# A change to a kernel

A Trainium2 kernel in raw Bass. Each change is traced through the code before it is run; then its result is given, and at the end why.

## The inputs

From the reference program:

~~~python
kernel_name = 'mk_seq_postln_d4_jaxref_r8_2ce64b'
~~~

The reference program's inputs, by name, type and shape:

~~~text
L0_attn_query: float32 [1, 2048, 128]
L0_attn_Wq: float32 [128, 128]
L0_attn_bq: float32 [128]
L0_attn_Wk: float32 [128, 128]
L0_attn_bk: float32 [128]
L0_attn_Wv: float32 [128, 128]
L0_attn_bv: float32 [128]
L0_attn_Wo: float32 [128, 128]
L0_attn_bo: float32 [128]
L0_ffn_router_w: float32 [8, 128]
L0_ffn_router_b: float32 [8]
L0_ffn_w1: float32 [8, 1024, 128]
L0_ffn_b1: float32 [8, 1024]
L0_ffn_w2: float32 [8, 128, 512]
L0_ffn_b2: float32 [8, 128]
L1_attn_Wq: float32 [128, 128]
L1_attn_bq: float32 [128]
L1_attn_Wk: float32 [128, 128]
L1_attn_bk: float32 [128]
L1_attn_Wv: float32 [128, 128]
L1_attn_bv: float32 [128]
L1_attn_Wo: float32 [128, 128]
L1_attn_bo: float32 [128]
L1_attn_decay_param: float32 []
L1_ffn_w1_w: float32 [512, 128]
L1_ffn_w1_s: float32 [512]
L1_ffn_w2_w: float32 [512, 128]
L1_ffn_w2_s: float32 [512]
L1_ffn_h1_w: float32 [512, 512]
L1_ffn_h1_s: float32 [512]
L1_ffn_h2_w: float32 [512, 512]
L1_ffn_h2_s: float32 [512]
L1_ffn_w3_w: float32 [128, 512]
L1_ffn_w3_s: float32 [128]
L2_attn_W_in: float32 [128, 256]
L2_attn_conv_x_w: float32 [4, 1, 128]
L2_attn_conv_x_b: float32 [128]
L2_attn_conv_z_w: float32 [4, 1, 128]
L2_attn_conv_z_b: float32 [128]
L2_attn_W_xdbl: float32 [128, 96]
L2_attn_W_dt: float32 [64, 128]
L2_attn_inv_dt: float32 [128]
L2_attn_D: float32 [128]
L2_attn_W_out: float32 [256, 128]
L2_attn_b_out: float32 [128]
L2_ffn_wqkv: float32 [2, 128, 1536]
L2_ffn_q_scale: float32 [2, 64]
L2_ffn_k_scale: float32 [2, 64]
L2_ffn_wo: float32 [2, 512, 128]
L2_ffn_ln_g: float32 [2, 128]
L2_ffn_ln_b: float32 [2, 128]
L2_ffn_w1: float32 [2, 128, 682]
L2_ffn_b1: float32 [2, 682]
L2_ffn_w2: float32 [2, 341, 128]
L2_ffn_b2: float32 [2, 128]
L3_attn_scaling: float32 [64]
L3_attn_qkv_w: float32 [1536, 128]
L3_attn_qkv_b: float32 [1536]
L3_attn_o_w: float32 [128, 1024]
L3_attn_o_b: float32 [128]
L3_ffn_w1_w: float32 [512, 128]
L3_ffn_w1_s: float32 [512]
L3_ffn_w2_w: float32 [512, 128]
L3_ffn_w2_s: float32 [512]
L3_ffn_h1_w: float32 [512, 512]
L3_ffn_h1_s: float32 [512]
L3_ffn_h2_w: float32 [512, 512]
L3_ffn_h2_s: float32 [512]
L3_ffn_w3_w: float32 [128, 512]
L3_ffn_w3_s: float32 [128]
~~~

## The kernel

This version passes the check below. Parts that the changes do not touch are left out, as marked.

~~~python
from contextlib import ExitStack
import numpy as np
import concourse.bass as bass
from concourse import mybir
F32 = mybir.dt.float32
BF16 = mybir.dt.bfloat16
F16 = mybir.dt.float16
I32 = mybir.dt.int32
U32 = mybir.dt.uint32
ALU = mybir.AluOpType
ACT = mybir.ActivationFunctionType
AX = mybir.AxisListType
# ... lines 13 to 36 left out
class Signal:
    def __init__(self, sem, base):
        self.sem, self.base = sem, base
    def __call__(self, n):
        return self.sem, self.base + n
class Core:
    NWK = 21700
    def __init__(self, nc, ctx, A):
        def sb(name, shape, dt=F32):
            return ctx.enter_context(nc.sbuf_tensor(name, shape, dt))
        self.nc, self.ctx, self.A = nc, ctx, A
        self.X = sb("X", [P, NT, P])
        self.XT = sb("XT", [P, T + 1])
        self.CB = sb("CB", [P, NC])
        self.CBB = sb("CBB", [P, NBC], BF16)
        self.W0 = sb("W0", [P, 12288])
        self.W1 = sb("W1", [P, 5632])
        self.W2 = sb("W2", [P, 1512])
        self.WK = sb("WK", [P, self.NWK])
        self.WO2 = sb("WO2", [P, 256])
        self.XB = sb("XB", [P, 4, P])
        self.ST = sb("ST", [P, 4, 4, 6])
        self.MV = sb("MV", [P, 4, 4, 2])
        self.NR = sb("NR", [P, 3, 256])
        self.SX = sb("SX", [P, 32])
        self.PS = ctx.enter_context(nc.psum_tensor("PS", [P, 8, 512], F32))
        self.eye = self.CB[:, OFF["ident"][0]:OFF["ident"][0] + 128]
        self.x_keep = nc.dram_tensor("x_keep", (P, T), F32, kind="Internal").ap()
        self.sems, self.raised, self.retired = {}, {}, []
    def counter(self, name, n):
        if name not in self.sems:
            if self.retired:
                self.sems[name], self.raised[name] = self.retired.pop()
            else:
                self.sems[name], self.raised[name] = self.ctx.enter_context(self.nc.semaphore("s_" + name)), 0
        base = self.raised[name]
        self.raised[name] = base + n
        return Signal(self.sems[name], base)
# ... lines 75 to 77 left out
    def c(self, name, a=0, b=None, p0=0, p1=P):
        o, w = OFF[name]
        return self.CB[p0:p1, o + a:o + (w if b is None else b)]
# ... lines 81 to 83 left out
    def wk(self, off, n):
        assert off + n <= self.NWK, (off, n)
        return self.WK[:, off:off + n]
    def bank(self, b, n=512, p0=0, p1=P):
        return self.PS[p0:p1, b, 0:n]
def four(ap):
    return ap.rearrange("p (t f) -> p t f", t=4)
class Barrier:
    def __init__(self, k):
        self.end = k.counter("stage_end", 4)
# ... lines 94 to 96 left out
class Loads:
    def __init__(self, k):
        self.k = k
        names = ("cb", "x", "w2", "cb2", "cbb", "wout", "f1w", "l2w", "l3w", "f3w")
        self.cb, self.x, self.w2, self.cb2, self.cbb, self.wout, self.f1w, self.l2w, self.l3w, self.f3w = (
            k.counter("ld_" + n, 16) for n in names)
        self.moe = [k.counter("ld_expert%d" % x, 32) for x in range(8)]
# ... lines 104 to 118 left out
        e.dma_start(k.W1[:, :], A["f1w"]).then_inc(self.f1w.sem, 16)
# ... lines 120 to 126 left out
        e.dma_start(k.W0[:, 6228:11860], A["f3w"]).then_inc(self.f3w.sem, 16)
# ... lines 128 to 131 left out
class Transpose:
    def __init__(self, k, rows, banks=(0, 1)):
        self.k, self.rows, self.banks = k, rows, banks
        self.done = k.counter("x_transposed", 4)
        self.even = k.counter("xt_even", 2)
        self.odd = k.counter("xt_odd", 2)
# ... lines 138 to 162 left out
class ShiftedTranspose:
    def __init__(self, k):
        self.k = k
        self.done = k.counter("x_transposed", 4)
        self.lower = k.counter("xt_even", 4)
        self.upper = k.counter("xt_odd", 4)
# ... lines 169 to 203 left out
class LayerNorm:
    STEPS = 13
    def __init__(self, k, group=4):
        self.k, self.group = k, group
        self.added = k.counter("ln_added", NB)
        self.stats = k.counter("ln_stats", 8 * NB)
        self.step = k.counter("ln_steps", self.STEPS * NB // group)
        self.even = k.counter("x_even_rows", 8)
        self.odd = k.counter("x_odd_rows", 8)
# ... lines 213 to 255 left out
    def scales(self, b0):
        nr, n = self.k.NR, 4 * self.group
        return nr[:, 2, 4 * b0:4 * b0 + n], nr[:, 2, 16 + 4 * b0:16 + 4 * b0 + n], nr[:, 2, 32 + 4 * b0:32 + 4 * b0 + n]
def four4(ap):
    return ap.rearrange("p (s j) -> p s j", j=4)
class L0Attention:
    BIAS, MAX, SHIFT, VBIAS = range(1, 5)
    SUM, INV, KN, QN = range(1, 5)
    def __init__(self, k, ld):
        self.k, self.ld = k, ld
        wk = k.wk
        self.wqkv, self.wo = k.W2[:, 0:384], k.W2[:, 384:512]
        tiles = lambda ap: ap.rearrange("p (t f) -> p t f", t=NT)
        self.Q, self.K, self.V = tiles(wk(0, 2048)), tiles(wk(2048, 2048)), tiles(wk(4096, NT * 129))
        o = 4096 + NT * 129
        self.TMP = [wk(o + i * 512, 512) for i in range(2)]
        o += 1024
        self.K4 = [four(wk(o + i * 512, 512)) for i in range(2)]
        o += 1024
        self.R = four(wk(o, 576))
        o += 576
        self.QT, self.CQT = wk(o, 2048), wk(o + 2048, 2048)
        o += 4096
        self.NUM = [wk(o + i * 288, 288) for i in range(3)]
        o += 864
        self.AO = tiles(wk(o, 2048))
        o += 2048
        self.SM = [wk(o + i * 64, 64) for i in range(2)]
        self.AT = self.QT
        self.xt = Transpose(k, self.x_loaded)
        self.ones = k.counter("v_ones", 1)
        self.biased = k.counter("x_biased", 1)
        self.proj = k.counter("l0_qkv", 16)
        self.soft = k.counter("l0_shifted", 64)
        self.exps = k.counter("l0_exp", 16)
        self.norm = k.counter("l0_normed", 64)
        self.comp = k.counter("l0_complement", 16)
        self.scaled = k.counter("l0_k_scaled", 16)
        self.kv = k.counter("l0_kv", 16)
        self.r = k.counter("l0_r", 8)
        self.qtr = k.counter("l0_q_transposed", 4)
        self.qt = k.counter("l0_qt", 4)
        self.cqt = k.counter("l0_cqt", 4)
        self.num = k.counter("l0_numerators", 32)
        self.sine = k.counter("l0_sine_part", 32)
        self.cosine = k.counter("l0_cosine_part", 32)
        self.quot = k.counter("l0_quotient", 48)
        self.ao = k.counter("l0_ao", 16)
        self.aotr = k.counter("l0_ao_transposed", 4)
        self.at = k.counter("l0_at", 4)
        self.out = k.counter("l0_out", 4)
        self.ln = LayerNorm(k)
# ... lines 308 to 312 left out
        k, PS = self.k, self.k.PS
# ... lines 314 to 370 left out
        k, PS, c = self.k, self.k.PS, self.k.c
# ... lines 372 to 404 left out
    def dve(self, e):
        k, PS, c = self.k, self.k.PS, self.k.c
# ... lines 407 to 445 left out
        for t in range(NT + 1):
            if t < NT:
                nb = self.NUM[t % 3]
                for i in range(2):
                    n, half = 2 * t + i, nb[:, 144 * i:144 * i + 144]
                    e.wait_ge(*self.sine(n + 1))
                    e.scalar_tensor_tensor(out=half, in0=PS[:, 2 + n % 4, 144:288], scalar=c("cos", t, t + 1), in1=half, op0=ALU.mult, op1=ALU.add).then_inc(self.cosine.sem)
# ... lines 453 to 481 left out
class Experts:
    def __init__(self, k, ld, rows):
        self.k, self.ld = k, ld
        wk = k.wk
# ... lines 486 to 490 left out
        self.S1 = [wk(16384 + i * 512, 512) for i in range(3)]
        self.HF = [wk(17920 + i * 512, 512) for i in range(3)]
        self.HP = [wk(19456 + i * 512, 512).bitcast(F16).rearrange("p (s n) -> p s n", s=2) for i in range(4)]
# ... lines 494 to 501 left out
        self.GT = k.XT
        self.router = k.W2[:, 512:520]
        self.rows = rows
# ... lines 505 to 509 left out
        self.wl = k.counter("moe_w_low", 64)
# ... lines 511 to 520 left out
        self.silu = k.counter("moe_silu", 128)
        self.gated = k.counter("moe_gated", 128)
# ... lines 523 to 528 left out
        self.ln = LayerNorm(k)
# ... lines 530 to 532 left out
    def w_parts(self, x, part):
        W0 = self.k.W0
        for src, o, n in ((W0[:, x * 1024:(x + 1) * 1024], 0, 256), (W0[:, 8192 + x * 512:8192 + (x + 1) * 512], 1024, 128)):
            yield src[:, part * n:(part + 1) * n], slice(o + part * n, o + (part + 1) * n)
    def pe(self, e):
        k, PS = self.k, self.k.PS
# ... lines 539 to 552 left out
        def first(i):
            b, x, kb = self.job(i)
            s_ = slice(b * 512, (b + 1) * 512)
            if i < 32 and not kb:
                e.wait_ge(*self.wl(8 * x + 8))
            if not i:
                e.wait_ge(*self.xl(4))
            for half in range(2):
                bk, o = (i % 2, kb * 128) if not half else (2 + i % 3, 512 + kb * 128)
                if not half and i >= 2:
                    e.wait_ge(*self.silu(i - 1))
                if half and i >= 3:
                    e.wait_ge(*self.hid(i - 2))
                e.matmul(k.bank(bk), self.WH[x][:, o:o + 128], self.XH[:, s_], start=True, stop=False)
                e.matmul(k.bank(bk), self.WL[x][:, o:o + 128], self.XH[:, s_], start=False, stop=False)
                e.matmul(k.bank(bk), self.WH[x][:, o:o + 128], self.XL[:, s_], start=False, stop=True).then_inc(self.up.sem)
# ... lines 569 to 617 left out
    def act(self, e):
# ... lines 619 to 621 left out
        for b in range(NB):
            s_ = slice(b * 512, (b + 1) * 512)
            e.wait_ge(*self.xtr(b + 1))
            e.activation(k.XT[:, s_], k.bank(b % 2), ACT.Copy)
            e.activation(self.XH[:, s_], k.bank(b % 2), ACT.Copy).then_inc(self.xh.sem)
        def w_high(x, part):
            if not part:
                e.wait_ge(*self.ld.moe[x](32))
            for src, q in self.w_parts(x, part):
                e.activation(self.WH[x][:, q], src, ACT.Copy, scale=64.0).then_inc(self.wh.sem)
# ... lines 632 to 635 left out
        for b in range(NB):
            s_ = slice(b * 512, (b + 1) * 512)
            e.wait_ge(*self.gtr(2 * b + 1))
            e.activation(self.GT[0:8, s_], k.bank(6, p1=8), ACT.Copy).then_inc(self.gt.sem)
            e.wait_ge(*self.gtr(2 * b + 2))
            e.activation(self.G3[0:96, s_], k.bank(7, p1=96), ACT.Copy).then_inc(self.gt.sem)
        for i in range(128 + 3):
            if i < 128:
                b, x, kb = self.job(i)
                if not kb:
                    n = i // 4
                    if n >= 2:
                        e.wait_ge(*self.gated(4 * (n - 1)))
                    e.wait_ge(*self.gbc(n + 1))
                    e.activation(self.GS[n % 2], k.bank(5), ACT.Copy).then_inc(self.gs.sem)
# ... lines 651 to 653 left out
                e.activation(self.S1[i % 3], k.bank(i % 2), ACT.Silu, bias=c("mb1", x * 8 + kb, x * 8 + kb + 1), scale=1.0 / 64).then_inc(self.silu.sem)
            if 1 <= i < 129:
# ... lines 656 to 659 left out
                e.activation(self.HP[j % 4][:, 0, :], self.HF[j % 3], ACT.Copy).then_inc(self.hh.sem)
            if i < 28:
                w_high(i // 4 + 1, i % 4)
            if i >= 3:
                b, x, kb = self.job(i - 3)
                if x == 7 and kb == 3:
# ... lines 666 to 668 left out
                    e.activation(k.XB[:, :, :].rearrange("p t f -> p (t f)"), k.bank(6 + b % 2), ACT.Copy, scale=1.0 / 512).then_inc(self.out.sem)
                    self.ln.act(e, b)
    def dve(self, e):
        k, PS, c = self.k, self.k.PS, self.k.c
        self.begin.meet(e)
        e.wait_ge(*self.ld.cb2(16))
        for b in range(NB):
            s_ = slice(b * 512, (b + 1) * 512)
            e.wait_ge(*self.xh(b + 1))
            e.tensor_tensor(self.XL[:, s_], k.bank(b % 2), self.XH[:, s_], ALU.subtract).then_inc(self.xl.sem)
        def w_low(x, part):
            for n, (src, q) in enumerate(self.w_parts(x, part)):
                e.wait_ge(*self.wh(8 * x + 2 * part + n + 1))
                e.scalar_tensor_tensor(out=self.WL[x][:, q], in0=src, scalar=64.0, in1=self.WH[x][:, q], op0=ALU.mult, op1=ALU.subtract).then_inc(self.wl.sem)
# ... lines 683 to 687 left out
        for i in range(128 + 3):
            if 2 <= i < 130:
                j = i - 2
                hb = self.HP[j % 4]
                e.wait_ge(*self.hh(j + 1))
                e.tensor_tensor(hb[:, 1, :], self.HF[j % 3], hb[:, 0, :], ALU.subtract).then_inc(self.hl.sem)
            if 1 <= i < 129:
# ... lines 695 to 697 left out
                e.wait_ge(*self.gated(j + 1))
                e.scalar_tensor_tensor(out=self.HF[j % 3], in0=k.bank(2 + j % 3), scalar=self.MB1[:, x * 8 + 4 + kb:x * 8 + 5 + kb], in1=self.S1[j % 3], op0=ALU.add, op1=ALU.mult).then_inc(self.hid.sem)
# ... lines 700 to 706 left out
    def gates(self, e):
        k, PS, c, top = self.k, self.k.PS, self.k.c, self.top
# ... lines 709 to 718 left out
        e.tensor_tensor(GW[:, 0, :], M8[:, :, 1], M8[:, :, 0], ALU.subtract).then_inc(top.sem)
# ... lines 720 to 739 left out
        e.tensor_tensor(RG, G, GP[:, :, 0:8], ALU.subtract).then_inc(top.sem)
# ... lines 741 to 743 left out
        e.tensor_tensor(RG, RG, GP[:, :, 32:40], ALU.subtract).then_inc(top.sem)
        e.wait_ge(*top(45))
        e.tensor_copy(GP[:, :, 64:72], RG).then_inc(top.sem)
    def pool(self, e):
        self.begin.meet(e)
        e.memset(self.GP, 0.0).then_inc(self.zero.sem)
        for i in range(128):
            s1 = self.S1[i % 3]
            if i % 4 == 0:
                e.wait_ge(*self.gs(i // 4 + 1))
            e.wait_ge(*self.silu(i + 1))
            e.tensor_tensor(s1, s1, self.GS[i // 4 % 2], ALU.mult).then_inc(self.gated.sem)
class DecayAttention:
# ... lines 757 to 759 left out
    def __init__(self, k, ld, rows):
        self.k, self.ld = k, ld
        wk = k.wk
        tiles = lambda ap: ap.rearrange("p (t f) -> p t f", t=NT)
        self.w = k.W2[:, 520:1032]
        self.QT, self.KT = wk(0, 2048), wk(2048, 2048)
        self.K, self.V = tiles(wk(4096, 2048)), tiles(wk(6144, 2048))
        self.DT, self.QDT = wk(8192, 128), wk(8320, 2048)
        self.DROW, self.SC = wk(10368, 128), wk(10496, 16)
        self.OT = wk(10896, 2048)
        self.TM = [wk(12944 + i * 512, 512) for i in range(4)]
        self.MS = tiles(wk(14992, 2048))
        self.PT = [wk(17040 + i * 512, 512) for i in range(2)]
        self.xt = Transpose(k, rows)
        self.begin = Barrier(k)
        self.biased = k.counter("x_biased", 1)
        self.dec = k.counter("l1_decay_scalars", 7)
        self.dexp = k.counter("l1_decay_exp", 6)
        self.proj = k.counter("l1_qk", 8)
        self.qk = k.counter("l1_qk_steps", 20)
        self.kexp = k.counter("l1_k_exp", 4)
        self.kvp = k.counter("l1_kv", 8)
        self.kvs = k.counter("l1_kv_steps", 24)
        self.kvexp = k.counter("l1_kv_exp", 8)
        self.kk = k.counter("l1_k_rows", 16)
        self.prod = k.counter("l1_products", 8)
        self.state = k.counter("l1_state", 15)
        self.score = k.counter("l1_scores", 4)
        self.prob = k.counter("l1_decayed", 4)
        self.outs = k.counter("l1_outputs", 4)
        self.ot = k.counter("l1_ot", 4)
        self.out = k.counter("l1_out", 4)
        self.ln = LayerNorm(k)
    def pe(self, e):
        k, PS, w = self.k, self.k.PS, self.w
        self.xt.pe(e)
        self.begin.meet(e)
        for b in range(NB):
            s_ = slice(b * 512, (b + 1) * 512)
# ... lines 799 to 824 left out
        for b in range(NB + 1):
            if b < NB:
# ... lines 827 to 830 left out
                for j in range(4):
                    s_ = slice((4 * b + j) * 128, (4 * b + j + 1) * 128)
# ... lines 833 to 855 left out
    def act(self, e):
        k, c, SC = self.k, self.k.c, self.SC
        self.xt.act(e)
        self.begin.meet(e)
        la = SC[:, 5:6]
        e.wait_ge(*self.dec(2))
        e.activation(SC[:, 2:3], SC[:, 1:2], ACT.Exp).then_inc(self.dexp.sem)
        e.wait_ge(*self.dec(3))
        e.activation(SC[:, 3:4], SC[:, 2:3], ACT.Ln).then_inc(self.dexp.sem)
        e.wait_ge(*self.dec(5))
        e.activation(self.DT, c("expn"), ACT.Exp, scale=la).then_inc(self.dexp.sem)
        e.activation(self.DROW, c("trow"), ACT.Exp, scale=la).then_inc(self.dexp.sem)
        e.activation(SC[:, 6:7], c("scol"), ACT.Exp, scale=la).then_inc(self.dexp.sem)
        e.wait_ge(*self.dec(6))
        e.activation(SC[:, 7:8], SC[:, 9:10], ACT.Exp).then_inc(self.dexp.sem)
# ... lines 871 to 878 left out
        for b in range(NB):
            e.wait_ge(*self.outs(b + 1))
            e.activation(self.OT[:, b * 512:(b + 1) * 512], k.bank(2 + b), ACT.Copy).then_inc(self.ot.sem)
        for b in range(NB):
            self.ln.act(e, b)
    def dve(self, e):
        k, PS, c, SC = self.k, self.k.PS, self.k.c, self.SC
        self.xt.dve(e)
        self.begin.meet(e)
        p_, la, dec = c("decay"), SC[:, 5:6], self.dec
        e.tensor_scalar(SC[:, 0:1], p_, -1.0, None, ALU.mult).then_inc(dec.sem)
        e.wait_ge(*dec(1))
        e.tensor_tensor(SC[:, 1:2], SC[:, 0:1], p_, ALU.min).then_inc(dec.sem)
        e.wait_ge(*self.dexp(1))
        e.tensor_scalar(SC[:, 2:3], SC[:, 2:3], 1.0, None, ALU.add).then_inc(dec.sem)
        e.wait_ge(*self.dexp(2))
        e.tensor_scalar(SC[:, 4:5], SC[:, 0:1], 0.0, SC[:, 3:4], ALU.max, ALU.add).then_inc(dec.sem)
        e.wait_ge(*dec(4))
        e.tensor_scalar(la, SC[:, 4:5], -1.0, None, ALU.mult).then_inc(dec.sem)
        e.wait_ge(*dec(5))
        e.tensor_scalar(SC[:, 9:10], la, 128.0, None, ALU.mult).then_inc(dec.sem)
        e.wait_ge(*self.dexp(3))
        e.tensor_tensor(self.DT, self.DT, c("tri"), ALU.mult).then_inc(dec.sem)
        for b in range(NB):
            s_, tb, at = slice(b * 512, (b + 1) * 512), self.TM[b], 5 * b
# ... lines 904 to 918 left out
        for p in range(10):
# ... lines 920 to 931 left out
            if 1 <= p < 9:
# ... lines 933 to 939 left out
                e.tensor_scalar(self.K[:, 2 * u:2 * u + 2, :], two(tb[:, 0:256]), SC[:, 6:7], None, ALU.mult).then_inc(self.kk.sem)
            if p >= 2:
# ... lines 942 to 945 left out
                for j in range(2):
                    t = 2 * u + j
                    src = PS[:, u % 2, j * 128:(j + 1) * 128]
                    if t == 0:
                        e.tensor_copy(self.MS[:, 1, :], src).then_inc(self.state.sem)
                    elif t < NT - 1:
                        e.wait_ge(*self.state(t))
                        e.scalar_tensor_tensor(out=self.MS[:, t + 1, :], in0=self.MS[:, t, :], scalar=SC[:, 7:8], in1=src, op0=ALU.mult, op1=ALU.add).then_inc(self.state.sem)
        for b in range(NB):
            e.wait_ge(*self.score(b + 1))
            if b >= 2:
                e.wait_ge(*self.outs(b - 1))
            e.tensor_tensor(four(self.PT[b % 2]), four(k.bank(6 + b % 2)), self.DT.unsqueeze(1).broadcast_to([P, 4, 128]), ALU.mult).then_inc(self.prob.sem)
        e.wait_ge(*self.biased(1))
        for b in range(NB):
            e.wait_ge(*self.out(b + 1))
            self.ln.dve(e, b, four(PS[:, 6 + b % 2, :]))
    def pool(self, e):
        k = self.k
# ... lines 965 to 977 stand in the diff
        self.begin = Barrier(k)
        self.wh = k.counter("tern_w_high", 4)
        self.wl = k.counter("tern_w_low", 4)
        self.xh = k.counter("tern_x_high", 4)
        self.xl = k.counter("tern_x_low", 4)
# ... lines 983 to 988 stand in the diff
        self.scaled = k.counter("tern_scaled", 4)
        self.ln = LayerNorm(k)
    def pe(self, e):
        k, PS = self.k, self.k.PS
        self.xt.pe(e)
        self.begin.meet(e)
        e.wait_ge(*self.wl(4))
        for n in range(32):
            b, ob, half = n // 8, n // 2 % 4, n % 2
            s_, o = slice(b * 512, (b + 1) * 512), half * 512 + ob * 128
            if n % 8 == 0:
                e.wait_ge(*self.xl(b + 1))
            if n >= 6:
                m = n - 6
                e.wait_ge(*(self.gated if m % 2 else self.silu)(m // 2 + 1))
# ... lines 1004 to 1022 stand in the diff
            if 27 + b > 20 + 4 * b:
                e.wait_ge(*self.gelu(27 + b))
# ... lines 1025 to 1031 stand in the diff
        self.xt.act(e)
        self.begin.meet(e)
        e.wait_ge(*self.loaded(16))
        for i in range(4):
            q = slice(i * 256, (i + 1) * 256)
            e.activation(self.WP[0][:, q], self.W[:, q], ACT.Copy).then_inc(self.wh.sem)
        for b in range(NB):
# ... lines 1039 to 1062 stand in the diff
            e.tensor_tensor(self.WP[1][:, q], self.W[:, q], self.WP[0][:, q], ALU.subtract).then_inc(self.wl.sem)
        for b in range(NB):
# ... lines 1065 to 1075 stand in the diff
            e.wait_ge(*self.last(b + 1))
            e.tensor_tensor(k.XB[:, :, :], four(PS[:, 2 + (b + 4) % 6, :]), c(f + "s3").unsqueeze(1).broadcast_to([P, 4, P]), ALU.mult).then_inc(self.scaled.sem)
            e.wait_ge(*self.scaled(b + 1))
# ... lines 1079 to 1084 stand in the diff
        wk = k.wk
        self.w_in, self.w_x, self.w_dt = k.W2[:, 1032:1288], k.W2[:, 1288:1384], k.W2[0:64, 1384:1512]
        self.w_out = k.WO2[:, :].rearrange("p (s f) -> p s f", s=2)
        self.PX, self.PZ = wk(0, 2051), wk(2051, 2051)
        self.U, self.ZS = wk(4102, 2048), wk(6150, 2048)
        self.DE, self.DU = wk(0, 2048), k.W0[:, 6228:8276]
        self.LOW = wk(8198, 2048)
        self.SPL = wk(10246, 1024).bitcast(BF16)
        RB = [wk(11270 + i * 2048, 2048) for i in range(5)]
# ... lines 1094 to 1132 left out
        self.ln = LayerNorm(k)
    L, HI, MD, PM = range(1, 5)
    def pe(self, e):
        k, PS = self.k, self.k.PS
# ... lines 1137 to 1142 left out
        for b in range(NB + 1):
# ... lines 1144 to 1152 left out
            if b:
                u = b - 1
                s_ = slice(u * 512, (u + 1) * 512)
# ... lines 1156 to 1197 left out
        for b in range(NB):
# ... lines 1199 to 1205 left out
            for j in range(4):
                s_ = slice((4 * b + j) * 128, (4 * b + j + 1) * 128)
# ... lines 1208 to 1242 left out
    def act(self, e):
        k, c, PS = self.k, self.k.c, self.k.PS
        self.xt.act(e)
        self.begin.meet(e)
        for b in range(NB):
            e.wait_ge(*self.proj(b + 1))
            e.activation(self.PX[:, 1 + b * 512:1 + (b + 1) * 512], k.bank(2 + b), ACT.Copy).then_inc(self.xz.sem)
        n = 4
        for b in range(NB + 2):
            if b < NB:
                s_ = slice(b * 512, (b + 1) * 512)
                e.wait_ge(*self.conv(4 * b + 4))
                e.activation(self.U[:, s_], self.TMP[:, s_], ACT.Silu, bias=c("cxb")).then_inc(self.u.sem)
                e.wait_ge(*self.proj(5 + b))
                e.activation(self.PZ[:, 1 + b * 512:1 + (b + 1) * 512], k.bank(2 + n % 4), ACT.Copy).then_inc(self.xz.sem)
                n += 1
            if 1 <= b < NB + 1:
                u = b - 1
                s_ = slice(u * 512, (u + 1) * 512)
                e.wait_ge(*self.low(2 * u + 1))
                e.activation(self.LOW[0:64, s_], PS[0:64, 2 + n % 4, :], ACT.Copy).then_inc(self.part.sem)
                n += 1
                e.wait_ge(*self.low(2 * u + 2))
                e.activation(self.SPL[0:32, s_], PS[0:32, 2 + n % 4, :], ACT.Copy).then_inc(self.part.sem)
                n += 1
                e.wait_ge(*self.rem(u + 1))
                e.activation(self.SPL[32:64, s_], self.REM[0:32, s_], ACT.Copy).then_inc(self.part.sem)
                e.wait_ge(*self.part(4 * u + self.MD))
                e.activation(self.MID[0:32, s_], self.SPL[32:64, s_], ACT.Copy).then_inc(self.part.sem)
            if b >= 2:
                s_ = slice((b - 2) * 512, (b - 1) * 512)
                e.wait_ge(*self.rem2(b - 1))
                e.activation(self.SPL[64:96, s_], self.REM[0:32, s_], ACT.Copy).then_inc(self.part3.sem)
# ... lines 1276 to 1280 left out
        e.activation(self.E1, self.E1, ACT.Exp, scale=-1.0).then_inc(self.dexp.sem)
        e.wait_ge(*self.dexp(1))
        for b in range(NB):
            s_ = slice(b * 512, (b + 1) * 512)
# ... lines 1285 to 1294 left out
        e.activation(self.ZS, self.ZS, ACT.Silu, bias=c("czb")).then_inc(self.zs.sem)
        for b in range(NB):
            self.ln.act(e, b)
    def decay_of(self, e, n):
# ... lines 1299 to 1302 left out
        e.activation(self.DA[n % 2], self.DE, ACT.Exp, scale=-float(n + 1)).then_inc(self.decay.sem)
    def copy_c(self, e, n, b):
# ... lines 1305 to 1308 left out
        e.activation(self.CS[i % 4], self.k.bank(2 + i % 2), ACT.Copy).then_inc(self.cs.sem)
    def dve(self, e):
        k, c, PS = self.k, self.k.c, self.k.PS
        self.xt.dve(e)
        self.begin.meet(e)
        for src in (self.PX, self.PZ):
            e.memset(src[:, 0:1], 0.0).then_inc(self.zero.sem)
            e.memset(src[:, 2049:2051], 0.0).then_inc(self.zero.sem)
        e.tensor_scalar(self.inv2, c("invdt"), 2.0, None, ALU.mult).then_inc(self.zero.sem)
        e.wait_ge(*self.zero(4))
        for b in range(NB + 2):
# ... lines 1320 to 1322 left out
            if 1 <= b < NB + 1:
                u = b - 1
                s_ = slice(u * 512, (u + 1) * 512)
                e.wait_ge(*self.part(4 * u + self.HI))
                bank = 2 + (7, 10, 13, 15)[u] % 4
                e.tensor_tensor(self.REM[0:32, s_], PS[0:32, bank, :], self.SPL[0:32, s_], ALU.subtract).then_inc(self.rem.sem)
            if b >= 2:
                u = b - 2
                s_ = slice(u * 512, (u + 1) * 512)
                e.wait_ge(*self.part(4 * u + self.PM))
                e.tensor_tensor(self.REM[0:32, s_], self.REM[0:32, s_], self.MID[0:32, s_], ALU.subtract).then_inc(self.rem2.sem)
# ... lines 1334 to 1339 left out
        for b in range(NB):
            s_ = slice(b * 512, (b + 1) * 512)
# ... lines 1342 to 1364 left out
        for b in range(NB):
            s_ = slice(b * 512, (b + 1) * 512)
# ... lines 1367 to 1371 left out
    def taps(self, e, dst, src, a, n, w, js, done, at):
        c = self.k.c
        for j in js:
            if not j:
                e.tensor_scalar(dst, src[:, a:a + n], c(w, 0, 1), None, ALU.mult).then_inc(done.sem)
            else:
                e.wait_ge(*done(at + j))
                e.scalar_tensor_tensor(out=dst, in0=src[:, a + j:a + j + n], scalar=c(w, j, j + 1), in1=dst, op0=ALU.mult, op1=ALU.add).then_inc(done.sem)
    def scale_in(self, e, n, b):
        i, s_ = 4 * n + b, slice(b * 512, (b + 1) * 512)
# ... lines 1382 to 1385 left out
    def pool(self, e):
# ... lines 1387 to 1391 left out
        for n in range(16):
            e.wait_ge(*self.scan(n + 1))
            for b in range(NB):
                i, s_ = 4 * n + b, slice(b * 512, (b + 1) * 512)
# ... lines 1396 to 1398 left out
class LocalAttention:
    STEPS = 15
    def __init__(self, k, ld, l):
        self.k, self.ld, self.l, self.begin = k, ld, l, Barrier(k)
        o0 = l * 3114
        self.wqkv = k.W0[:, o0:o0 + 1536]
        self.wo = k.W0[:, o0 + 1536:o0 + 2048].rearrange("p (k f) -> p k f", k=4)
# ... lines 1406 to 1485 left out
        s_ = slice(t * 128, (t + 1) * 128)
# ... lines 1487 to 1514 left out
        k, PS = self.k, self.k.PS
        q, z, before = self.QT[t % 2], self.KZ[t % 3], self.KZ[(t - 1) % 3]
# ... lines 1517 to 1535 left out
        k, PS = self.k, self.k.PS
# ... lines 1537 to 1552 left out
        k, PS, t = self.k, self.k.PS, i - 4
        bk, v, before = 6 + i % 2, self.VV[t % 6], self.VV[(t - 1) % 6]
# ... lines 1555 to 1592 left out
    def act_project(self, e, t):
# ... lines 1594 to 1597 left out
        e.activation(self.QK[t % 2].rearrange("p (b n) -> p b n", b=2), self.k.PS[:, 0:2, :], ACT.Copy).then_inc(self.qk.sem)
    def act_values(self, e, t):
# ... lines 1600 to 1602 left out
        e.activation(self.VV[t % 6], self.k.PS[:, 6 + (t + 1) % 2, :].rearrange("p (h d) -> p h d", h=8), ACT.Copy).then_inc(self.v.sem)
# ... lines 1604 to 1608 left out
    def act_turn_heads(self, e, t):
# ... lines 1610 to 1613 left out
        e.activation(self.QT[t % 2], k.PS[:, 4, :].rearrange("p (h n) -> p h n", h=4), ACT.Copy).then_inc(self.heads.sem)
        pv = k.PS[:, 5, :].rearrange("p (h n) -> p h n", h=4)
        z = self.KZ[t % 3].rearrange("p (h a) n -> p h a n", a=2)
        e.activation(z[0:64, :, 0, :], pv[0:64, :, :], ACT.Copy).then_inc(self.heads.sem)
# ... lines 1618 to 1691 left out
    def dve_top(self, e, t, hg):
        lo = 0 if t else 64
        src = self.k.PS[:, 2 * hg:2 * hg + 2, 0:384].rearrange("p b (h n) -> p b h n", h=2)[:, :, :, lo:192]
# ... lines 1695 to 1698 left out
    def pool(self, e):
# ... lines 1700 to 1703 left out
        for s in range(2):
            for hf in range(2):
                a, oh = self.l * 128 + s * 64 + hf * 32, 1 - hf
                scale = k.c("qks", a, a + 32).unsqueeze(1).broadcast_to([P, NT, 32])
# ... lines 1708 to 1728 left out
class LocalFeedForward:
    def __init__(self, k, ld, l, const=None):
        self.k, self.ld, self.l, self.const, self.begin = k, ld, l, const, Barrier(k)
        wk, o0 = k.wk, l * 3114
        self.w1 = k.W0[:, o0 + 2048:o0 + 2730]
        self.w2 = k.W0[:, o0 + 2730:o0 + 3114].rearrange("p (k f) -> p k f", k=3)
        self.HN = wk(0, 2048)
        self.FH = [wk(2048 + i * 1536, 1536).rearrange("p (k n) -> p k n", k=3) for i in range(2)]
        self.GE = [wk(5120 + i * 512, 512) for i in range(3)]
        self.X5 = wk(8192, 2048)
        self.YF = wk(10240, 2048).rearrange("p (s j f) -> p s j f", s=4, j=4)
        self.xt = ShiftedTranspose(k)
        self.kept = k.counter("x_kept_back", 16) if l else None
        self.summed = k.counter("ff_x_summed", 1) if l else None
        self.biased = k.counter("x_biased", 1)
        self.back = k.counter("ff_turned_back", 4)
        self.stats = k.counter("ff_stats", 32)
        self.step = k.counter("ff_steps", 13)
        self.even = k.counter("ff_rows_even", 2)
        self.odd = k.counter("ff_rows_odd", 2)
        self.turn = k.counter("ff_turned", 4)
        self.heven = k.counter("ff_in_even", 2)
        self.hodd = k.counter("ff_in_odd", 2)
        self.gate = k.counter("ff_gate", 12)
        self.value = k.counter("ff_value", 12)
        self.gelu = k.counter("ff_gelu", 12)
        self.gated = k.counter("ff_gated", 12)
        self.out = k.counter("ff_out", 4)
        self.added = None if l else k.counter("ff_added", 4)
        self.ln = LayerNorm(k) if l else None
# ... lines 1759 to 1761 left out
        k, PS = self.k, self.k.PS
# ... lines 1763 to 1821 left out
    def dve(self, e):
        k, c, l, nr, PS = self.k, self.k.c, self.l, self.k.NR, self.k.PS
# ... lines 1824 to 1848 left out
        for b in range(NB):
            if b >= 2:
                e.wait_ge(*self.out(b - 1))
            for kb, (off, w_) in enumerate(BLK3):
                n = 3 * b + kb
                e.wait_ge(*self.value(n + 1))
                e.wait_ge(*self.gelu(n + 1))
                e.scalar_tensor_tensor(out=self.FH[b % 2][0:w_, kb, :], in0=k.bank(self.bank_of(2 * n + 1), p1=w_), scalar=c("fb1", l * 6 + kb, l * 6 + kb + 1, p1=w_), in1=self.GE[n % 3][0:w_, :], op0=ALU.add, op1=ALU.mult).then_inc(self.gated.sem)
# ... lines 1857 to 1878 left out
class LastConstants:
    def __init__(self, k, ld):
        self.k, self.ld = k, ld
        self.wkv, self.WK2 = k.W1[:, 1024:1536], k.W1[:, 4608:5120]
        self.SC, self.QBS = k.SX[:, 0:8], k.SX[:, 8:16]
        self.scale = self.SC[:, 5:6]
        self.onvector = k.counter("l3_consts_vector", 3)
        self.onscalar = k.counter("l3_consts_scalar", 2)
        self.onpool = k.counter("l3_consts_pool", 6)
    def act(self, e):
        SC = self.SC
        e.wait_ge(*self.onvector(3))
        e.activation(SC[:, 2:3], SC[:, 1:2], ACT.Exp).then_inc(self.onscalar.sem)
        e.wait_ge(*self.onpool(2))
        e.activation(SC[:, 3:4], SC[:, 2:3], ACT.Ln).then_inc(self.onscalar.sem)
    def dve(self, e):
        SC, p = self.SC, self.k.c("scal")
        e.tensor_scalar(SC[:, 6:7], p, 0.0, None, ALU.max).then_inc(self.onvector.sem)
        e.tensor_scalar(SC[:, 0:1], p, -1.0, None, ALU.mult).then_inc(self.onvector.sem)
        e.wait_ge(*self.onvector(2))
        e.tensor_tensor(SC[:, 1:2], SC[:, 0:1], p, ALU.min).then_inc(self.onvector.sem)
    def pool(self, e):
        k, SC, done = self.k, self.SC, self.onpool
# ... lines 1902 to 1905 left out
        e.tensor_scalar(SC[:, 2:3], SC[:, 2:3], 1.0, None, ALU.add).then_inc(done.sem)
        e.wait_ge(*self.onvector(1))
        e.wait_ge(*self.onscalar(2))
        e.tensor_tensor(SC[:, 4:5], SC[:, 6:7], SC[:, 3:4], ALU.add).then_inc(done.sem)
        e.wait_ge(*done(3))
        e.tensor_scalar(self.scale, SC[:, 4:5], 8.0 * 1.442695041, None, ALU.mult).then_inc(done.sem)
        qb = k.c("qb").rearrange("p (h i) -> p h i", i=2)
        e.wait_ge(*done(4))
        e.tensor_scalar(self.QBS[0:64, 0:8], qb[0:64, :, 0], self.scale[0:64, :], None, ALU.mult).then_inc(done.sem)
        e.wait_ge(*done(5))
        e.tensor_scalar(self.QBS[64:128, 0:8], qb[64:128, :, 1], self.scale[64:128, :], None, ALU.mult).then_inc(done.sem)
class Attention:
# ... lines 1918 to 1923 left out
    def __init__(self, k, ld, const, rows):
        self.k, self.ld, self.const = k, ld, const
        wk = k.wk
# ... lines 1927 to 1965 left out
        self.rows = k.counter("l3_max_rows_copied", 32)
# ... lines 1967 to 1982 left out
        self.ln = LayerNorm(k, 1)
# ... lines 1984 to 2059 left out
    def pe_max(self, e, ji, u):
# ... lines 2061 to 2064 left out
        q, ts_, ks = self.QH[ji % 3], slice(t * 128, (t + 1) * 128), slice(n * 512, (n + 1) * 512)
# ... lines 2066 to 2074 left out
        k, PS = self.k, self.k.PS
# ... lines 2076 to 2086 left out
    def pe_scores(self, e, ji, kt):
        k, g = self.k, self.JOBS[ji][1] // 2
        s_, n = slice(kt * 128, (kt + 1) * 128), 16 * ji + kt
# ... lines 2090 to 2096 left out
        for j, (keys, queries) in enumerate(parts):
            for i in range(2):
                own = slice(64 * i, 64 * i + 64)
# ... lines 2100 to 2122 left out
        PS = self.k.PS
# ... lines 2124 to 2130 left out
        PS = self.k.PS
# ... lines 2132 to 2168 left out
    def act_keys(self, e, n):
        k, c, g, b, bk = self.k, self.k.c, n // 4, n % 4, n % 4
        s_ = slice(b * 512, (b + 1) * 512)
        e.wait_ge(*self.kproj(n + 1))
        e.activation(self.KH[:, g, s_], k.bank(bk), ACT.Identity, bias=c("kb", g, g + 1)).then_inc(self.khigh.sem)
    def act_project(self, e, ji):
# ... lines 2175 to 2180 left out
        e.activation(self.QH[ji % 3], k.bank(5), ACT.Identity, scale=self.const.scale, bias=self.const.QBS[:, p:p + 1]).then_inc(self.qhigh.sem)
        e.activation(self.QF[ji % 2], k.bank(5), ACT.Identity, scale=self.const.scale, bias=self.const.QBS[:, p:p + 1]).then_inc(self.qf.sem)
    def act_row(self, e, ji):
# ... lines 2184 to 2186 left out
        e.activation(self.MX[ji % 2], self.k.bank(5), ACT.Copy).then_inc(self.rows.sem)
    def act_exp(self, e, ji, kt):
# ... lines 2189 to 2195 left out
        e.activation(self.PTB[kt // 2 % 2][:, kt % 2, :, :], self.k.PS[:, 2 * (kt % 2):2 * (kt % 2) + 2, :], ACT.Exp, scale=1.0 / 64).then_inc(self.exp.sem)
    def act_output(self, e, ji):
# ... lines 2198 to 2200 left out
        e.activation(self.OU, self.k.bank(4), ACT.Copy).then_inc(self.ou.sem)
    def act_denominators(self, e, ji):
# ... lines 2203 to 2205 left out
        e.activation(self.DN, self.k.bank(5), ACT.Copy).then_inc(self.dcopy.sem)
# ... lines 2207 to 2265 left out
    def dve_keys(self, e, n):
        k, g, b, bk = self.k, n // 4, n % 4, n % 4
        e.wait_ge(*self.khigh(n + 1))
        s_ = slice(b * 512, (b + 1) * 512)
        e.scalar_tensor_tensor(out=self.KL[:, g, s_], in0=k.bank(bk), scalar=k.c("kb", g, g + 1), in1=self.KH[:, g, s_], op0=ALU.add, op1=ALU.subtract).then_inc(self.klow.sem)
# ... lines 2271 to 2275 left out
    def dve_low(self, e, ji):
# ... lines 2277 to 2279 left out
        e.tensor_tensor(self.QL[ji % 3], self.QF[ji % 2], self.QH[ji % 3], ALU.subtract).then_inc(self.qlow.sem)
# ... lines 2281 to 2314 left out
    def dve_last_invert(self, e):
        e.wait_ge(*self.den(32))
        e.wait_ge(*self.ot(31))
        for j in range(4):
            s_ = slice(j * 128, (j + 1) * 128)
            e.reciprocal(self.RC[:, s_], self.k.PS[:, 5, s_]).then_inc(self.rden.sem)
    def pool(self, e):
# ... lines 2322 to 2324 left out
        e.tensor_tensor(k.X[:, :, :], k.X[:, :, :], k.c("ob").unsqueeze(1).broadcast_to([P, NT, P]), ALU.add).then_inc(self.biased.sem)
# ... lines 2326 to 2351 left out
            e.wait_ge(*self.rwide(32 * ji + 32))
        else:
            e.wait_ge(*self.rden(35))
        e.tensor_tensor(self.OT[:, ji % 8, :], self.OU, self.RC, ALU.mult).then_inc(self.ot.sem)
def program(nc, A, out):
    ctx = ExitStack()
    with ctx:
        k = Core(nc, ctx, A)
        ld = Loads(k)
# ... lines 2361 to 2367 stand in the diff
        la0 = LocalAttention(k, ld, 0)
        ff0 = LocalFeedForward(k, ld, 0)
        la1 = LocalAttention(k, ld, 1)
# ... lines 2371 to 2377 stand in the diff
        after_moe, after_f1, after_mamba = l1.begin, mamba.begin, la0.begin
        s_out = k.counter("out", 16)
        block = ctx.enter_context(nc.Block())
        @block.sync
        def _(e):
            ld.sp(e)
            if UPTO > 5:
                ld.sp_later(e, after_moe, after_f1, after_mamba, la0.kept, ff1)
            if UPTO > 6:
                l3.sp(e)
# ... lines 2388 to 2419 left out
def lay_out(i):
# ... lines 2421 to 2445 left out
    for k, m in (("f1", "L1_ffn_"), ("f3", "L3_ffn_")):
        s[k + "s1"], s[k + "s2"] = cols(i[m + "w1_s"]), cols(i[m + "w2_s"])
        s[k + "h1"], s[k + "h2"] = cols(i[m + "h1_s"]), cols(i[m + "h2_s"])
# ... lines 2449 to 2458 left out
    for b, (o, w) in enumerate(BLK3):
# ... lines 2460 to 2467 left out
    s["ob"] = rows(i["L3_attn_o_b"])
# ... lines 2469 to 2496 left out
    for k, m in (("f1w", "L1_ffn_"), ("f3w", "L3_ffn_")):
# ... lines 2498 to 2502 left out
    half = np.arange(0, 64, 2, dtype=f)
    inv = (f(1.0) / f(10000.0) ** (half / f(64))).astype(f)
    fr = t.astype(f)[:, None] * inv[None]
    base = (half + f(0.4 * 64)) / f(1.4 * 64)
    pw = (t - T // 2).astype(f) / f(32)
    sc = base[None] ** pw[:, None]
    co, si = np.cos(fr), np.sin(fr)
    tb = np.stack([8 * co * sc, 8 * si * sc, -8 * si * sc, co / sc, si / sc, -si / sc]).astype(f)
# ... lines 2511 to 2523 left out
~~~

## The check

Each version is built for the chip and then run in the instruction-level simulator with its race detector on. The run must end, and the outputs must be finite and agree with the reference within bounds. A version can fail by a data race, a semaphore race, a deadlock, NaN or inf, wrong values, a read of memory that it has not written, or a refusal by the build. The simulator fills memory that was never written with NaN and refuses most reads of bytes that still belong to an earlier tile.

## Change 1, to the kernel above

~~~diff
--- before.py
+++ after.py
@@ -965,13 +965,21 @@
         self.begin.meet(e)
         e.tensor_tensor(k.X[:, :, :], k.X[:, :, :], k.c("l1bo").unsqueeze(1).broadcast_to([P, NT, P]), ALU.add).then_inc(self.biased.sem)
 class Ternary:
-    def __init__(self, k, W, loaded, f, rows, banks=(0, 1)):
+    BY = [2.0 ** -7, 2.0 ** -14]
+    def __init__(self, k, W, aux, loaded, f, rows, banks=(0, 1)):
         self.k, self.W, self.loaded, self.f = k, W, loaded, f
         wk = k.wk
         by_k = lambda ap: ap.rearrange("p (k n) -> p k n", k=4)
-        self.H1, self.H2 = by_k(wk(0, 8192)), by_k(wk(8192, 8192))
+        half = lambda ap: by_k(ap.bitcast(F16))
+        self.HA = [half(wk(i * 4096, 4096)) for i in range(2)]
+        self.HB = [half(wk(8192 + i * 4096, 4096)) for i in range(2)]
+        self.G2 = by_k(wk(0, 8192))
         self.S1 = [wk(16384 + i * 512, 512) for i in range(3)]
-        self.h1, self.h2, self.w3 = by_k(W[:, 1024:3072]), by_k(W[:, 3072:5120]), by_k(W[:, 5120:5632])
+        self.h = [by_k(W[:, 1024 + i * 2048:3072 + i * 2048]) for i in range(2)]
+        self.w3 = by_k(W[:, 5120:5632])
+        self.HP = [[half(aux[:, i * 2048 + j * 1024:i * 2048 + (j + 1) * 1024]) for j in range(2)] for i in range(2)]
+        self.GT = [aux[:, 4096 + i * 512:4608 + i * 512] for i in range(3)]
+        self.SC = aux[:, 5632:5644]
         self.WP = [wk(17920 + i * 512, 512).bitcast(F16) for i in range(2)]
         self.XP = [wk(18944 + i * 1024, 1024).bitcast(F16) for i in range(2)]
         self.xt = Transpose(k, rows, banks)
@@ -983,6 +991,15 @@
         self.first = k.counter("tern_first", 32)
         self.silu = k.counter("tern_silu", 16)
         self.gated = k.counter("tern_gated", 16)
+        self.scales = k.counter("tern_scales", 3)
+        self.hh0 = k.counter("tern_h1_high", 4)
+        self.hl0 = k.counter("tern_h1_low", 4)
+        self.hh1 = k.counter("tern_h2_high", 4)
+        self.hl1 = k.counter("tern_h2_low", 4)
+        self.high0 = k.counter("tern_gated_high", 16)
+        self.low0 = k.counter("tern_gated_low", 16)
+        self.high1 = k.counter("tern_gelu_high", 16)
+        self.low1 = k.counter("tern_gelu_low", 16)
         self.mid = k.counter("tern_middle", 32)
         self.gelu = k.counter("tern_gelu", 32)
         self.last = k.counter("tern_last", 4)
@@ -1004,19 +1021,23 @@
             for j, (p, q) in enumerate(((0, 0), (1, 0), (0, 1))):
                 i = e.matmul(k.bank(2 + n % 6), self.WP[p][:, o:o + 128], self.XP[q][:, s_], start=j == 0, stop=j == 2)
             i.then_inc(self.first.sem)
+        e.wait_ge(*self.hl0(4))
         for n in range(32):
             layer, b, ob = n // 16, n // 4 % 4, n % 4
-            s_ = slice(b * 512, (b + 1) * 512)
-            wl, src = (self.h1, self.H1) if not layer else (self.h2, self.H2)
+            s_, o = slice(b * 512, (b + 1) * 512), slice(ob * 128, (ob + 1) * 128)
+            wp, src = self.HP[layer], self.HB if layer else self.HA
+            if n == 16:
+                e.wait_ge(*self.hl1(4))
             if ob == 0:
-                e.wait_ge(*(self.gelu if layer else self.gated)(4 * b + 4))
+                e.wait_ge(*(self.low1 if layer else self.low0)(4 * b + 4))
             m = 32 + n - 6
             if m >= 32:
                 e.wait_ge(*self.gelu(m - 31))
             else:
                 e.wait_ge(*(self.gated if m % 2 else self.silu)(m // 2 + 1))
             for kb in range(4):
-                i = e.matmul(k.bank(2 + (n + 2) % 6), wl[:, kb, ob * 128:(ob + 1) * 128], src[:, kb, s_], start=kb == 0, stop=kb == 3)
+                for j, (p, q) in enumerate(((0, 0), (1, 0), (0, 1))):
+                    i = e.matmul(k.bank(2 + (n + 2) % 6), wp[p][:, kb, o], src[q][:, kb, s_], start=kb == 0 and j == 0, stop=kb == 3 and j == 2)
             i.then_inc(self.mid.sem)
         for b in range(NB):
             e.wait_ge(*self.gelu(20 + 4 * b))
@@ -1025,7 +1046,7 @@
             for j in range(4):
                 t = 4 * b + j
                 for kb in range(4):
-                    i = e.matmul(PS[:, 2 + (b + 4) % 6, j * 128:(j + 1) * 128], self.H1[:, kb, t * 128:(t + 1) * 128], self.w3[:, kb, :], start=kb == 0, stop=kb == 3)
+                    i = e.matmul(PS[:, 2 + (b + 4) % 6, j * 128:(j + 1) * 128], self.G2[:, kb, t * 128:(t + 1) * 128], self.w3[:, kb, :], start=kb == 0, stop=kb == 3)
             i.then_inc(self.last.sem)
     def act(self, e):
         k, c, f = self.k, self.k.c, self.f
@@ -1039,24 +1060,41 @@
             s_ = slice(b * 512, (b + 1) * 512)
             self.xt.ready(e, b)
             e.activation(self.XP[0][:, s_], k.XT[:, s_], ACT.Copy).then_inc(self.xh.sem)
-        for n in range(16):
-            ob = n % 4
-            if n >= 3:
-                e.wait_ge(*self.gated(n - 2))
-            e.wait_ge(*self.first(2 * n + 1))
-            e.activation(self.S1[n % 3], k.bank(2 + 2 * n % 6), ACT.Silu, scale=c(f + "s1", ob, ob + 1)).then_inc(self.silu.sem)
-        for n in range(32):
-            layer, b, ob = n // 16, n // 4 % 4, n % 4
-            s_ = slice(b * 512, (b + 1) * 512)
-            dst, sc = (self.H2, "h1") if not layer else (self.H1, "h2")
-            e.wait_ge(*self.mid(n + 1))
-            e.activation(dst[:, ob, s_], k.bank(2 + (n + 2) % 6), ACT.Gelu, scale=c(f + sc, ob, ob + 1)).then_inc(self.gelu.sem)
+        for n in range(17):
+            if n < 16:
+                ob = n % 4
+                if n >= 3:
+                    e.wait_ge(*self.gated(n - 2))
+                e.wait_ge(*self.first(2 * n + 1))
+                e.activation(self.S1[n % 3], k.bank(2 + 2 * n % 6), ACT.Silu, scale=c(f + "s1", ob, ob + 1)).then_inc(self.silu.sem)
+            if n:
+                m = n - 1
+                e.wait_ge(*self.gated(m + 1))
+                e.activation(self.HA[0][:, m % 4, m // 4 * 512:(m // 4 + 1) * 512], self.GT[m % 3], ACT.Copy).then_inc(self.high0.sem)
+        for i in range(4):
+            e.activation(self.HP[1][0][:, i, :], self.h[1][:, i, :], ACT.Copy).then_inc(self.hh1.sem)
+        e.wait_ge(*self.scales(3))
+        for n in range(33):
+            if n < 32:
+                layer, b, ob = n // 16, n // 4 % 4, n % 4
+                if 3 <= n < 16:
+                    e.wait_ge(*self.high1(n - 2))
+                    e.wait_ge(*self.low1(n - 2))
+                e.wait_ge(*self.mid(n + 1))
+                dst = self.G2[:, ob, b * 512:(b + 1) * 512] if layer else self.S1[n % 3]
+                e.activation(dst, k.bank(2 + (n + 2) % 6), ACT.Gelu, scale=self.SC[:, 4 + n // 16 * 4 + ob:5 + n // 16 * 4 + ob]).then_inc(self.gelu.sem)
+            if 1 <= n <= 16:
+                m = n - 1
+                e.wait_ge(*self.gelu(n))
+                e.activation(self.HB[0][:, m % 4, m // 4 * 512:(m // 4 + 1) * 512], self.S1[m % 3], ACT.Copy, scale=self.BY[1]).then_inc(self.high1.sem)
         for b in range(NB):
             self.ln.act(e, b)
     def dve(self, e):
         k, PS, c, f = self.k, self.k.PS, self.k.c, self.f
         self.xt.dve(e)
         self.begin.meet(e)
+        for i, (s, by) in enumerate((("s2", self.BY[0]), ("h1", 1 / self.BY[0]), ("h2", 1 / self.BY[1]))):
+            e.tensor_scalar(self.SC[:, 4 * i:4 * i + 4], c(f + s), by, None, ALU.mult).then_inc(self.scales.sem)
         for i in range(4):
             q = slice(i * 256, (i + 1) * 256)
             e.wait_ge(*self.wh(i + 1))
@@ -1065,11 +1103,23 @@
             s_ = slice(b * 512, (b + 1) * 512)
             e.wait_ge(*self.xh(b + 1))
             e.tensor_tensor(self.XP[1][:, s_], k.XT[:, s_], self.XP[0][:, s_], ALU.subtract).then_inc(self.xl.sem)
+        e.wait_ge(*self.scales(3))
         for n in range(16):
-            b, ob = n // 4, n % 4
+            ob = n % 4
+            if n >= 3:
+                e.wait_ge(*self.high0(n - 2))
+                e.wait_ge(*self.low0(n - 2))
             e.wait_ge(*self.first(2 * n + 2))
             e.wait_ge(*self.silu(n + 1))
-            e.scalar_tensor_tensor(out=self.H1[:, ob, b * 512:(b + 1) * 512], in0=k.bank(2 + (2 * n + 1) % 6), scalar=c(f + "s2", ob, ob + 1), in1=self.S1[n % 3], op0=ALU.mult, op1=ALU.mult).then_inc(self.gated.sem)
+            e.scalar_tensor_tensor(out=self.GT[n % 3], in0=k.bank(2 + (2 * n + 1) % 6), scalar=self.SC[:, ob:ob + 1], in1=self.S1[n % 3], op0=ALU.mult, op1=ALU.mult).then_inc(self.gated.sem)
+        for i in range(4):
+            e.wait_ge(*self.hh1(i + 1))
+            e.tensor_tensor(self.HP[1][1][:, i, :], self.h[1][:, i, :], self.HP[1][0][:, i, :], ALU.subtract).then_inc(self.hl1.sem)
+        for n in range(16):
+            s_ = slice(n // 4 * 512, (n // 4 + 1) * 512)
+            e.wait_ge(*self.gelu(n + 1))
+            e.wait_ge(*self.high1(n + 1))
+            e.scalar_tensor_tensor(out=self.HB[1][:, n % 4, s_], in0=self.S1[n % 3], scalar=self.BY[1], in1=self.HB[0][:, n % 4, s_], op0=ALU.mult, op1=ALU.subtract).then_inc(self.low1.sem)
         for b in range(NB):
             if b:
                 e.wait_ge(*self.ln.added(b))
@@ -1079,6 +1129,18 @@
             self.ln.dve(e, b, k.XB[:, :, :])
     def pool(self, e):
         self.begin.meet(e)
+        e.wait_ge(*self.loaded(16))
+        for i in range(4):
+            if i:
+                e.wait_ge(*self.hl0(i))
+            e.tensor_copy(self.HP[0][0][:, i, :], self.h[0][:, i, :]).then_inc(self.hh0.sem)
+            e.wait_ge(*self.hh0(i + 1))
+            e.tensor_tensor(self.HP[0][1][:, i, :], self.h[0][:, i, :], self.HP[0][0][:, i, :], ALU.subtract).then_inc(self.hl0.sem)
+        for n in range(16):
+            s_ = slice(n // 4 * 512, (n // 4 + 1) * 512)
+            e.wait_ge(*self.gated(n + 1))
+            e.wait_ge(*self.high0(n + 1))
+            e.tensor_tensor(self.HA[1][:, n % 4, s_], self.GT[n % 3], self.HA[0][:, n % 4, s_], ALU.subtract).then_inc(self.low0.sem)
 class Mamba:
     def __init__(self, k, ld, rows):
         self.k, self.ld = k, ld
@@ -2361,7 +2423,7 @@
         l0 = L0Attention(k, ld)
         moe = Experts(k, ld, l0.ln.rows)
         l1 = DecayAttention(k, ld, moe.ln.rows)
-        f1 = Ternary(k, k.W1[:, :], ld.f1w, "f1", l1.ln.rows)
+        f1 = Ternary(k, k.W1[:, :], k.W0[:, 6228:11872], ld.f1w, "f1", l1.ln.rows)
         mamba = Mamba(k, ld, f1.ln.rows)
         for ended in ("l0_", "moe_", "l1_"):
             k.retire(ended)
@@ -2371,7 +2433,7 @@
         const = LastConstants(k, ld)
         ff1 = LocalFeedForward(k, ld, 1, const)
         l3 = Attention(k, ld, const, ff1.ln.rows)
-        f3 = Ternary(k, k.W0[:, 6228:11860], ld.f3w, "f3", l3.ln.rows, (4, 5))
+        f3 = Ternary(k, k.W0[:, 6228:11860], k.W0[:, 0:5644], ld.f3w, "f3", l3.ln.rows, (4, 5))
         stages = (l0, moe, l1, f1, mamba, la0, ff0, la1, ff1, l3, f3)
         ends = (1, 2, 3, 4, 5, 9, 10, 11)
         stages = stages[:ends[UPTO - 1]]
~~~

### Trace

1. The diff, hunk by hunk.
   - `Ternary.__init__`: adds `BY`, `aux`, fp16 views `HA`, `HB`, the fp32 view `G2`, the weight list `h`, and `HP`, `GT`, `SC` inside `aux`.
   - Counters: `scales` 3; `hh0`, `hl0`, `hh1`, `hl1` 4 each; `high0`, `low0`, `high1`, `low1` 16 each.
   - `pe`: the middle matmuls become twelve fp16 products on banks 2 to 7, with new waits; the last matmul reads `G2`.
   - `act`: high parts of the gated values, of `h[1]` and of the first gelu, plus `SC` scales.
   - `dve`: writes `SC`, writes `GT` instead of `H1`, and forms the low parts of `h[1]` and of the gelu.
   - `pool`: splits `h[0]` and forms the low part of the gated values.
   - `program`: `aux` is `W0[:, 6228:11872]` for f1 and `W0[:, 0:5644]` for f3.

2. Shapes. `HA[i]` is 4096 fp32 words, or 8192 fp16 elements, which gives k=4, n=2048. The two `HA` fill wk 0..8192 and the two `HB` fill 8192..16384. `S1` starts at 16384, `WP` at 17920 and `XP` at 18944, all unchanged. `HP[i][j]` is 1024 words, or 2048 fp16, as 4 x 512; the last ends at 4096. `GT[2]` is 5120..5632 and `SC` is 5632..5644. The width 5644 matches both slices, and 6228+5644 = 11872 is below 12288. No SBUF tensor grows.

3. Does anything else own the W0 bytes? In f1 the expert weights are dead after the MoE stage. Local layer weights use `o0 = l * 3114`, ending at 6228, so a prefetch of them is disjoint from the f1 aux. The f3w load targets 6228:11860, and its gating wait is left out. Mamba, which comes later, already uses `k.W0[:, 6228:8276]` as `DU`, so that load has to follow Mamba, and `after_mamba` is passed for it. In f3, `W` is 6228:11860 and aux is 0:5644, disjoint. The local layers that used 0:6228 are over, and every new aux access follows `self.begin.meet(e)`. The printed lines show no conflicting owner.

4. First loop, slots of `GT`. DVE n=0 waits `first(2)` and `silu(1)`, writes `GT[0]` and raises `gated` to 1. ACT at n=1 issues silu 1, then waits `gated(1)` and writes `HA[0]`, `high0`=1. Pool waits `gated(1)` and `high0(1)`, subtracts, `low0`=1. DVE n=3 reuses `GT[0]` after `high0(1)` and `low0(1)`, so both readers are finished. At n=15 it waits for 13 of each, covering n=12 in the same slot. `S1[n%3]` is still guarded by `gated(n-2)`.

5. Can that loop stall? DVE n=3 needs `low0(1)`, and Pool first does the weight split: `loaded(16)`, then copy i, `hh0(i+1)`, subtract, and `hl0(i)` before the next copy. None of these waits on DVE or PE. ACT issues silu n before it waits `gated(n)`, and DVE n-1 needs `silu(n)`, from the earlier iteration. PE group 2n+1 needs `gated(n-2)`, and group 2n needs `silu(n-2)`. At ACT n=16 only `gated(16)` is awaited, which needs `silu(16)`, `high0(13)`, `low0(13)` and `first(32)`. No cycle.

6. Pool operands: `h[0]`, `HP`, `GT` and `HA` are all SBUF, so the Trainium skill's ban on GpSimd in PSUM is met. Its warning that consecutive Pool instructions are no barrier between the cores is also covered: the subtract waits on `hh0(i+1)`.

7. Does PE see both parts of the layer-0 input? `hl0(4)` follows all `hh0`. For b=0 it waits `low0(4)`, for b=3 `low0(16)`. Pool raised those after `high0(n+1)`, so ACT's high writes come before through that chain. The slice `s_` of block b covers exactly n=4b..4b+3.

8. PSUM. Middle n uses bank `2 + (n+2) % 6`, as before. n=0 is bank 4, last used by first group 26, and it waits `silu(14)`. n=5 follows `gated(16)`; n=6 waits `gelu(1)`; n=31 waits `gelu(26)`, the reader of n=25 in the same bank. The start flag is set only for kb=0, j=0, and stop only for kb=3, j=2, so one group of twelve accumulates without a clear in the middle. Two groups never share a bank while open.

9. ACT's second loop. n=0 overwrites `S1[0]`, last read by gated 15, and `gated(16)` was waited. n=1 and n=2 are covered likewise. n=3 waits `high1(1)` and `low1(1)`: iteration 1 issued high1 for m=0, and DVE's low1 needs `gelu(1)` and `high1(1)`. Before that DVE needs only `hh1(4)`, which ACT raises before the loop. At n=15, counts of 13 cover n=12 in slot 0.

10. Suspicion: ACT n=16 waits `mid(17)` before it issues the high part of m=15. Could PE need that part for matmul 16? PE n=16 waits `hl1(4)`, `low1(4)` and `gelu(11)`, all reachable. `mid(17)` arrives, then gelu 17 and high1 16 run, then DVE's low1 16. PE n=20 asks `low1(8)`, n=24 `low1(12)` and n=28 `low1(16)`, while ACT n=17 onward waits only `mid`. The suspicion closes.

11. `G2` lies on `HA`. The first write to it is ACT n=16, after `mid(17)`. Per the Trainium skill, matmuls complete in program order, so all layer-0 matmuls that read `HA` are done. Pool's reads and writes ended before `low0(16)`, which PE waited at n=12. `HB` has its own range, and PE reads it while `G2` is being written. The last matmuls wait `gelu(20+4b)`, so block b of `G2` is complete. For b=0, bank 6 also needs `gelu(27)`, which covers gelu n=26, that bank's last reader.

12. Scales. `SC[0:4]` = s2/128, `SC[4:8]` = h1*128, `SC[8:12]` = h2*16384. The gated value is stored at 2^-7 and layer 0 uses index 4+ob; the first gelu's high and low parts are at 2^-14 and layer 1 uses index 8+ob. `G2` is unscaled, matching the unchanged `s3`. ACT waits `scales(3)` before reading. Each constant serves four columns, matching `ob` 0..3.

13. Range of fp16. Overflow needs a gated value above 8.4 million or a gelu above 10^9. The other side is small values: with 2^-14, subnormal spacing 2^-24 gives a low-part rounding near 2^-11 absolute after rescaling. For hidden activations well above 1 that is negligible. The magnitudes of weights and scales are not shown. Three ternary-style sums over 512 terms with a product of two branches plausibly give large values, and the exponents suit that. This is the remaining numeric doubt.

14. Semaphores. Nine new names are made before the `retire` loop, and f3 reuses the names with raised bases. The visible names stay below the 256 on the core, of which some are reserved, though the full total cannot be formed. In each new counter every count has a single incrementing engine: Pool for `hh0`, `hl0`, `low0`; ACT for `hh1`, `high0`, `high1`; DVE for `scales`, `hl1`, `low1`. Increment totals equal the declared 3, 4 and 16.

15. Weights and the later reload of W1: Pool's reads of `h[0]` precede `hl0(4)`, waited by PE before its own end; DVE's reads of `h[1]` precede `hl1(4)`. The next stage's barrier therefore lies after both. DVE reads `h[1]` after `hh1`, which ACT raised after its `loaded(16)`.

16. Weighing: no ordering, slot or scale fault was found. The riskiest new access is ACT's write of `G2` over `HA`, closed by `e.wait_ge(*self.mid(n + 1))` at n=16. What remains is fp16 range at 2^-14 and the hidden load gating. The forecast is a pass.

Verdict before the run: it passes the check (chance of passing: 87 in 100).

### Result

The version passed the check. It also gave the right result on a Trainium2 chip.

## Why change 1 passed

A near version produced NaN or inf:

~~~text
NonfiniteError: WK has 227 nonfinite elements, 0.34637451171875%
~~~

From that version to this one:

~~~diff
--- before.py
+++ after.py
@@ -966,5 +966,5 @@
         e.tensor_tensor(k.X[:, :, :], k.X[:, :, :], k.c("l1bo").unsqueeze(1).broadcast_to([P, NT, P]), ALU.add).then_inc(self.biased.sem)
 class Ternary:
-    BY = 16.0
+    BY = [2.0 ** -7, 2.0 ** -14]
     def __init__(self, k, W, aux, loaded, f, rows, banks=(0, 1)):
         self.k, self.W, self.loaded, self.f = k, W, loaded, f
@@ -1087,5 +1087,5 @@
                 m = n - 1
                 e.wait_ge(*self.gelu(n))
-                e.activation(self.HB[0][:, m % 4, m // 4 * 512:(m // 4 + 1) * 512], self.S1[m % 3], ACT.Copy, scale=self.BY).then_inc(self.high1.sem)
+                e.activation(self.HB[0][:, m % 4, m // 4 * 512:(m // 4 + 1) * 512], self.S1[m % 3], ACT.Copy, scale=self.BY[1]).then_inc(self.high1.sem)
         for b in range(NB):
             self.ln.act(e, b)
@@ -1094,5 +1094,5 @@
         self.xt.dve(e)
         self.begin.meet(e)
-        for i, (s, by) in enumerate((("s2", self.BY), ("h1", 1 / self.BY), ("h2", 1 / self.BY))):
+        for i, (s, by) in enumerate((("s2", self.BY[0]), ("h1", 1 / self.BY[0]), ("h2", 1 / self.BY[1]))):
             e.tensor_scalar(self.SC[:, 4 * i:4 * i + 4], c(f + s), by, None, ALU.mult).then_inc(self.scales.sem)
         for i in range(4):
@@ -1120,5 +1120,5 @@
             e.wait_ge(*self.gelu(n + 1))
             e.wait_ge(*self.high1(n + 1))
-            e.scalar_tensor_tensor(out=self.HB[1][:, n % 4, s_], in0=self.S1[n % 3], scalar=self.BY, in1=self.HB[0][:, n % 4, s_], op0=ALU.mult, op1=ALU.subtract).then_inc(self.low1.sem)
+            e.scalar_tensor_tensor(out=self.HB[1][:, n % 4, s_], in0=self.S1[n % 3], scalar=self.BY[1], in1=self.HB[0][:, n % 4, s_], op0=ALU.mult, op1=ALU.subtract).then_inc(self.low1.sem)
         for b in range(NB):
             if b:
~~~

The schedule was sound. The easiest break was magnitude. The middle layers now take fp16 operands: ACT casts the gated values from `GT` into `HA[0]`, and the gelu values from `S1` into `HB[0]`. The rule comes from the fp16 format: nothing above 65504 is finite.

`BY = [2.0 ** -7, 2.0 ** -14]` keeps it. A gated value may reach about 8.4 million before `HA[0]` overflows, and a gelu value about 1.07e9 before `HB[0]` does. The scale is undone exactly, being a power of two, by `1 / self.BY[0]` and `1 / self.BY[1]` in `SC`, which ACT applies in the two Gelu passes.

The near version had `BY = 16.0`, so either value overflowed above 4094. Its message reports 227 nonfinite elements in WK, 0.34637451171875%, which makes 65536 elements: 128 partitions by 512, the size of one block written to `HA` or `HB`. Only the scale lines differ, so overflow in a cast is the cause. Which cast came first is likely but not named: the gated one, `HA[0]`, runs earlier.

The reuse of `HA` as `G2` holds by `e.wait_ge(*self.mid(n + 1))` at n=16, with matmuls completing in program order as the Trainium skill states.

The trace in hindsight. The forecast was right. Step 13 decided it: its limits of 8.4 million and 10^9 recount correctly, and it named the fp16 range as the remaining numeric doubt. Step 12 followed the factors through and found them cancelled. Step 13 rested on a guess about magnitudes ("plausibly give large values"), since the magnitudes of weights and scales are not shown; the near run supports it, with values above 4094. Step 3 rested on left-out load gating, and step 14 on a semaphore total that could not be formed. The pass settles the build, the load gating in the simulated run and the accuracy at these inputs; the separate chip run also gave the right result.

To carry over. When fp32 intermediates are split into fp16 high and low parts, work out the largest value that each scale factor lets through before 65504, and check that a power of two removes the same factor in a later scale.
